# A change to a kernel

A Trainium2 kernel in raw Bass. Each change is traced through the code before it is run; then its result is given, and at the end why.

## The inputs

From the reference program:

~~~python
kernel_name = 'mk_recurrent_d2_jaxref_r8_4d73da'
~~~

The reference program's inputs, by name, type and shape:

~~~text
L0_attn_x: float32 [1, 1024, 256]
L0_attn_w_qkv: float32 [256, 768]
L0_attn_w_out: float32 [256, 256]
L0_attn_ln_scale: float32 [16]
L0_attn_ln_bias: float32 [16]
L0_ffn_gate_W_packed: int32 [2048, 128]
L0_ffn_gate_scales: float32 [2048, 8]
L0_ffn_up_W_packed: int32 [2048, 128]
L0_ffn_up_scales: float32 [2048, 8]
L0_ffn_down_W_packed: int32 [256, 1024]
L0_ffn_down_scales: float32 [256, 64]
L1_attn_Wq: float32 [256, 2048]
L1_attn_Wk: float32 [256, 512]
L1_attn_Wv: float32 [256, 512]
L1_attn_Wo: float32 [2048, 256]
L1_attn_bo: float32 [256]
L1_ffn_router_w: float32 [32, 256]
L1_ffn_expert_bias: float32 [32]
L1_ffn_gate_w: float32 [32, 128, 256]
L1_ffn_up_w: float32 [32, 128, 256]
L1_ffn_down_w: float32 [32, 256, 128]
L1_ffn_shared_gate_w: float32 [128, 256]
L1_ffn_shared_up_w: float32 [128, 256]
L1_ffn_shared_down_w: float32 [256, 128]
~~~

## The kernel

This version passes the check below. Parts that the changes do not touch are left out, as marked.

~~~python
from contextlib import ExitStack
import numpy as np
import concourse.bass as bass
from concourse import mybir
ALU = mybir.AluOpType
ACT = mybir.ActivationFunctionType
F32 = mybir.dt.float32
F32R = mybir.dt.float32r
BF16 = mybir.dt.bfloat16
I32 = mybir.dt.int32
U32 = mybir.dt.uint32
AX_X = mybir.AxisListType.X
P = 128
TOK = 1024
NT = TOK // P
D = 256
NC = D // P
HALF = 512
NHALF = TOK // HALF
# ... lines 20 to 25 stand in the diff
BLK = 32
GELU_C, GELU_K = 0.7978845608028654, 0.044715
H1, G1, D1 = 16, 4, 128
REP = H1 // G1
CAP = 30.0
PAIR = 2
NE, TOPK, ALPHA = 32, 4, 7.0
U1 = NE + 1
OFF = [sum((NT - i) * P for i in range(j)) for j in range(NT + 1)]
TRI = OFF[NT]
def spans(width):
    return [(a, min(a + HALF, width)) for a in range(0, width, HALF)]
def build_program(nc, x_in, wqkv_in, wout_in, lns_in, lnb_in, packed_in, scales_in,
                  wqk_in, wv_in, wo_in, bo_in, rw_in, eb_in, experts_in,
                  ident_in, rope0_in, cos1_in, sin1_in, dist_in, iota_in, out):
    gates_dram = nc.dram_tensor("gates_scratch", (NE, TOK), F32, kind="Internal").ap()
    with ExitStack() as ctx:
        def sem(name):
            return ctx.enter_context(nc.semaphore(name))
        def alloc(scope):
            return lambda name, shape, dt=F32: scope.enter_context(nc.sbuf_tensor(name, shape, dt))
        sb = alloc(ctx)
        ident = sb("ident", [P, P])
        x_tok = sb("x_tok", [P, NT, D])
        xn_tok = sb("xn_tok", [P, NT, D])
# ... lines 51 to 61 left out
        sb = alloc(l0)
        V0 = sb("V0", [P, NT, H0, D0 + 1])
# ... lines 64 to 70 left out
        hv = sb("hv", [P, NT, 2 * H0])
        hsd = sb("hsd", [P, NT, 2 * H0])
        hr = sb("hr", [P, NT, 2 * H0])
# ... lines 74 to 80 stand in the diff
        o_tok = xn_tok
        oT_hi, oT_lo = xT_hi, xT_lo
        l0m = ExitStack()
        sb = alloc(l0m)
# ... lines 85 to 97 left out
        sb = alloc(l0w)
# ... lines 99 to 103 left out
        sb = alloc(l0w)
# ... lines 105 to 112 left out
        sb = alloc(l0a)
        stack = sb("stack", [P, 2, 2, H0, 4, D0])
        QT = sb("QT", [P, H0 // 2, TOK], F32R)
        KT = sb("KT", [P, H0 // 2, TOK], F32R)
        A0 = sb("A0", [P, 2, TRI])
        l0a.close()
        l0.close()
# ... lines 120 to 126 stand in the diff
        sin1 = sb("sin1", [P, TOK])
        dist = sb("dist", [P, TOK])
        wqk = sb("wqk", [P, 2, NC, D1])
        wqk_hi = sb("wqk_hi", [P, 2, NC, D1], F32R)
        wqk_lo = sb("wqk_lo", [P, 2, NC, D1], F32R)
        q_hi = sb("q_hi", [P, 2, TOK], F32R)
        q_lo = sb("q_lo", [P, 2, TOK], F32R)
        k_hi = sb("k_hi", [P, 2, TOK], F32R)
        k_lo = sb("k_lo", [P, 2, TOK], F32R)
# ... lines 136 to 143 stand in the diff
        cT_lo = sb("cT_lo", [P, PAIR, TOK], F32R)
        wo = sb("wo", [P, 2, PAIR, D])
        wo_hi = sb("wo_hi", [P, PAIR, D], F32R)
        wo_lo = sb("wo_lo", [P, PAIR, D], F32R)
# ... lines 148 to 150 left out
        wv_lo = q_lo[:, 1, :].rearrange("p (c n) -> p c n", c=NC)
        rw = sb("rw", [P, NC, NE])
        rw_hi = sb("rw_hi", [P, NC, NE], F32R)
        rw_lo = sb("rw_lo", [P, NC, NE], F32R)
# ... lines 155 to 160 stand in the diff
        r_sum = sb("r_sum", [P, NT, 1])
# ... lines 162 to 164 left out
        sb = alloc(l1b)
# ... lines 166 to 179 left out
        ps = ctx.enter_context(nc.psum_tensor("ps", [P, 8, HALF], F32))
        psf = ps[:, :, :].rearrange("p b n -> p (b n)")
        in_x, in_const, in_wqkv, in_l0c = sem("in_x"), sem("in_const"), sem("in_wqkv"), sem("in_l0c")
        in_wout, in_pk, in_l1c = sem("in_wout"), [sem("in_pk0"), sem("in_pk1")], sem("in_l1c")
        in_wqk, in_wo, in_wv = [sem("in_wqk0"), sem("in_wqk1")], [sem("in_wo0"), sem("in_wo1")], sem("in_wv")
# ... lines 185 to 195 left out
        hvar_ready, hsd_ready = sem("hvar_ready"), sem("hsd_ready")
# ... lines 197 to 203 stand in the diff
        nib_ready, relu_ready, w0_ready, w0_hi_ready, w0_lo_ready = (
            sem("nib_ready"), sem("relu_ready"), sem("w0_ready"), sem("w0_hi_ready"), sem("w0_lo_ready"))
        gu0_copied, square_ready, g0_ready = sem("gu0_copied"), sem("square_ready"), sem("g0_ready")
# ... lines 207 to 209 left out
            sem("gu0_ps"), sem("g2_ready"), sem("inner_ready"), sem("th0_ready"), sem("h0_ready"), sem("dn0_ps"))
# ... lines 211 to 221 stand in the diff
                                                            sem("sp_a"), sem("sp_b"), sem("gates_ready"))
        gT_ps, gT_ready, gates_out = sem("gT_ps"), sem("gT_ready"), sem("gates_out")
# ... lines 224 to 230 left out
        def _(sp):
# ... lines 232 to 236 left out
            for J in range(NJ):
# ... lines 238 to 242 left out
                if J == 1:
                    sp.dma_start(rope0[:], rope0_in).then_inc(in_l0c, 16)
                    sp.dma_start(lns[:, 0, :], to_all(lns_in, D0)).then_inc(in_l0c, 16)
                    sp.dma_start(lns[:, 1, :], to_all(lnb_in, D0)).then_inc(in_l0c, 16)
                    sp.dma_start(wout[:], wout_in.rearrange("(c p) n -> p c n", p=P)).then_inc(in_wout, 16)
            sp.wait_ge(x_ready, NT)
            sp.dma_start(rw[:], rw_in).then_inc(in_router, 16)
            sp.dma_start(ebias[:], to_all(eb_in, NE)).then_inc(in_router, 16)
            sp.dma_start(iota[:], iota_in).then_inc(in_router, 16)
            sp.dma_start(wv, wv_in.rearrange("(p c) n -> p c n", c=NC)).then_inc(in_wv, 16)
            sp.dma_start(cos1[:], cos1_in).then_inc(in_l1c, 16)
            sp.dma_start(sin1[:], sin1_in).then_inc(in_l1c, 16)
            sp.dma_start(dist[:], dist_in).then_inc(in_l1c, 16)
# ... lines 256 to 273 stand in the diff
                if u < NE:
                    if u >= 2:
                        sp.wait_ge(up_ready, 2 * (u - 1))
                    sp.dma_start(pb[:, u % 2], gates_dram[u:u + 1, :].to_broadcast((P, TOK))).then_inc(in_pb[u % 2], 16)
                if u + 3 < U1:
                    sp.wait_ge(e_ready, u + 1)
                    sp.dma_start(eraw[:, u % 3], experts_in[u + 3]).then_inc(in_ew[u % 3], 16)
            for t in range(NT):
                sp.wait_ge(x_ready, NT + t + 1)
                sp.dma_start(out[0, t * P:(t + 1) * P, :], x_tok[:, t, :]).then_inc(out_sent, 16)
            sp.wait_ge(out_sent, 16 * NT)
        @block.tensor
        def _(pe):
# ... lines 287 to 298 left out
            def qkv0():
                pe.wait_ge(wqkv_ready, 1)
                for t in range(NT):
# ... lines 302 to 306 left out
                    tk = slice(t * P, (t + 1) * P)
# ... lines 308 to 322 left out
            def turn_f0(t):
                if t >= 2:
                    pe.wait_ge(g0_ready, t - 1)
                for c in range(NC):
                    last = pe.transpose(ps[:, 6 + t % 2, c * P:(c + 1) * P], f0T[:, c, t * P:(t + 1) * P], ident[:])
                last.then_inc(f_ps, 1)
            def scores0(h, j):
                n = h * NT + j
# ... lines 331 to 358 stand in the diff
                        last = pe.transpose(ps[:, k, i * P:(i + 1) * P], o_tok[:, 4 * half + i, c * P:(c + 1) * P],
                                            ident[:])
# ... lines 361 to 363 left out
                for t in range(NT):
                    if t >= 2:
                        pe.wait_ge(x_ready, t - 1)
                    tk = slice(t * P, (t + 1) * P)
# ... lines 368 to 371 left out
            def gate_up(s, w_hi, w_lo, done):
                half = s % 2
                tk = slice(half * HALF, (half + 1) * HALF)
# ... lines 375 to 406 left out
            for h in range(H0 + 1):
                for j in range(NT):
                    if h < H0:
# ... lines 410 to 415 stand in the diff
            pe.wait_ge(xT_ready, 4 * NC)
            pe.wait_ge(rw_ready, 1)
            for t in range(NT):
                tk = slice(t * P, (t + 1) * P)
# ... lines 420 to 424 left out
            for t in range(NT):
                if t >= 2:
                    pe.wait_ge(v_read, t - 1)
                tk = slice(t * P, (t + 1) * P)
# ... lines 429 to 434 left out
            def side_slot():
# ... lines 436 to 444 stand in the diff
                pe.wait_ge(wqk_ready, n + 1)
                o = side_slot()
                tk = slice(half * HALF, (half + 1) * HALF)
                for c in range(NC):
                    last = mm3(o, wqk_hi[:, n % 2, c], wqk_lo[:, n % 2, c], xT_hi[:, c, tk], xT_lo[:, c, tk],
                               c == 0, c == NC - 1)
                last.then_inc(pj_ps, 1)
# ... lines 452 to 458 stand in the diff
                o = 1024 * (n % 2)
                kk = slice(j * P, (j + 1) * P)
# ... lines 461 to 465 left out
            def context(h, t):
# ... lines 467 to 477 left out
            def turn_context(h, half):
                pe.wait_ge(c_ready, 3 * h + (2 if half == 0 else 3))
                o = side_slot()
                for i in range(4):
                    last = pe.transpose(o[:, i * P:(i + 1) * P], ctx_tok[:, h % 2, 4 * half + i, :], ident[:])
# ... lines 483 to 496 stand in the diff
                    last = pe.transpose(o[0:NE, i * P:(i + 1) * P], r_d[:, 4 * half + i, :], ident[:])
                last.then_inc(gT_ps, 1)
            for step in STEPS1:
                {"project": project, "scores": scores1, "context": context, "turn": turn_context,
                 "out": project_out1, "gates": turn_gates}[step[0]](*step[1:])
            pe.wait_ge(s_added, (H1 // PAIR) * NT)
# ... lines 503 to 527 left out
        def _(act):
# ... lines 529 to 589 left out
            for t in range(NT + 1):
                if t < NT:
# ... lines 592 to 594 left out
                    for m, places in ((0, slice(0, 4, 2)), (1, slice(0, 2))):
                        src = qk_tok[:, t, m * D:(m + 1) * D].rearrange("p (h a d) -> p h a d", h=H0, a=1)
                        act.activation(stack[:, t % 2, m, :, places, :].bitcast(F32R),
                                       src.to_broadcast((P, H0, 2, D0)), ACT.Copy).then_inc(stk_hi, 1)
                if t >= 1:
                    r = t - 1
                    for q in (0, 2):
                        act.wait_ge(stk_ps, 4 * r + q + 1)
                        act.activation((QT, KT)[q // 2][:, 0:4, r * P:(r + 1) * P],
                                       ps[:, q, :].rearrange("p (i n) -> p i n", i=4), ACT.Copy).then_inc(stk_read_act, 1)
                    act.wait_ge(f_ps, t)
# ... lines 606 to 611 stand in the diff
                    act.wait_ge(s0_ps, n + 1)
# ... lines 613 to 623 stand in the diff
                act.activation(oT_hi[:, c, half * HALF:(half + 1) * HALF], ps[:, k, :], ACT.Copy).then_inc(oT_hi_ready, 1)
            layernorm_sd(1)
            act.wait_ge(in_router, 48)
            act.activation(rw_hi[:], rw[:], ACT.Copy).then_inc(rw_hi_ready, 1)
            act.wait_ge(in_wv, 16)
            act.activation(wv_hi, wv, ACT.Copy).then_inc(wv_hi_ready, 1)
            layernorm_hi(1)
            def split_wqk(n):
                act.wait_ge(in_wqk[n % 2], 16 * (n // 2 + 1))
                if n >= 2:
                    act.wait_ge(pj_ps, 2 * (n - 1))
                act.activation(wqk_hi[:, n % 2], wqk[:, n % 2], ACT.Copy).then_inc(wqk_hi_ready, 1)
            def split_wo(m):
                act.wait_ge(in_wo[m % 2], 16 * (m // 2 + 1))
                if m >= 1:
                    act.wait_ge(s_ps, NT * m)
# ... lines 640 to 659 stand in the diff
                act.wait_ge(s1_bias, n + 1)
                act.activation(cap[:, n % 2, 0:w], cap[:, n % 2, 0:w], ACT.Tanh, scale=1.0 / (CAP * float(D1) ** 0.5))\
                    .then_inc(act_step, 1)
                act.wait_ge(act_step, n + 1)
                if j == 0 and h >= 2:
# ... lines 665 to 676 stand in the diff
                    act.activation(r_b[:], r_a[:], ACT.Exp, scale=-1.0).then_inc(sp_a, 1)
                elif part == 1:
                    act.wait_ge(sp_b, 1)
                    act.activation(r_d[:], r_c[:], ACT.Ln).then_inc(sp_a, 1)
                elif part == 2:
# ... lines 682 to 689 stand in the diff
                    act.wait_ge(dn1_ps, 2 * (u - 2))
                act.activation(e_hi[:, u % 3], eraw[:, u % 3], ACT.Copy).then_inc(e_hi_ready, 1)
            act.wait_ge(s_added, (H1 // PAIR) * NT)
# ... lines 693 to 715 left out
        def _(dve):
            steps = [0]
            def link(ins):
                steps[0] += 1
                ins.then_inc(vec, 1)
                dve.wait_ge(vec, steps[0])
# ... lines 722 to 732 left out
            def layernorm_norm(layer):
                dve.wait_ge(sd_ready, layer + 1)
                rsqrt(ln_sd[:], ln_var[:], ln_r[:], ln_t[:])
                for t in range(NT):
                    dve.tensor_scalar(xn_tok[:, t, :], x_tok[:, t, :], ln_mv[:, t, 0:1], ln_r[:, t:t + 1],
                                      ALU.subtract, ALU.mult).then_inc(xn_ready, 1)
            def layernorm_lo(layer):
                for k in range(2 * NHALF):
                    half, c = k // NC, k % NC
                    dve.wait_ge(xT_hi_ready, 4 * layer + k + 1)
# ... lines 743 to 748 stand in the diff
            dve.memset(V0[:, :, :, D0:D0 + 1], 1.0)
# ... lines 750 to 770 left out
            hd = dict(h=2 * H0)
# ... lines 772 to 824 left out
            for t in range(NT + 1):
# ... lines 826 to 834 left out
                if t >= 1:
# ... lines 836 to 839 left out
                                        ps[:, q, :].rearrange("p (i n) -> p i n", i=4)).then_inc(stk_read_dve, 1)
# ... lines 841 to 867 stand in the diff
                dve.wait_ge(oT_hi_ready, k + 1)
                dve.tensor_tensor(oT_lo[:, c, tk], ps[:, k, :], oT_hi[:, c, tk].bitcast(F32), ALU.subtract)\
                    .then_inc(oT_ready, 1)
            for t in range(NT):
# ... lines 872 to 874 left out
                dve.tensor_tensor(x_tok[:, t, :], x_tok[:, t, :], mix0_b[:, t % 2, :], ALU.add).then_inc(x_ready, 1)
# ... lines 876 to 882 left out
            dve.tensor_tensor(wv_lo, wv, wv_hi.bitcast(F32), ALU.subtract).then_inc(wv_ready, 1)
# ... lines 884 to 888 left out
            for t in range(NT):
                dve.wait_ge(v_ps, t + 1)
# ... lines 891 to 919 stand in the diff
                dve.wait_ge(s1_ps, n + 1)
                if n >= 2:
                    dve.wait_ge(s1_exp, n - 1)
                slope = float(np.float32(2.0) ** np.float32(-(h + 1) * 8.0 / H1))
                dve.scalar_tensor_tensor(out=cap[:, n % 2, 0:w], in0=dist[:, 0:w], scalar=slope,
                                         in1=psf[:, 1024 * (n % 2):1024 * (n % 2) + w], op0=ALU.mult, op1=ALU.add)\
                    .then_inc(s1_bias, 1)
            def context(h, r):
# ... lines 928 to 932 left out
                if h >= 2 and r == 0:
                    dve.wait_ge(cT_ps, 2 * (h - 1))
                o = ps[:, 4 + k % 2, 0:tiles * (D1 + 1)].rearrange("p (t d) -> p t d", t=tiles)
                link(dve.reciprocal(c_rden[:, 0:tiles], o[:, :, D1:D1 + 1]))
# ... lines 937 to 946 stand in the diff
                    dve.wait_ge(s_added, NT * m)
                dve.tensor_tensor(s_tok[:, t, :], ps[:, 6 + side_of["out", m, t] % 2, 0:D],
                                  bo[:] if m == 0 else s_tok[:, t, :], ALU.add).then_inc(s_added, 1)
            def router(part):
                if part == 0:
                    dve.wait_ge(sp_a, 1)
                    dve.tensor_scalar(r_c[:], r_b[:], 1.0, None, ALU.add).then_inc(sp_b, 1)
# ... lines 954 to 982 left out
                elif part < 9 + TOPK:
                    k = part - 9
                    it = iota[:].rearrange("p (t e) -> p t e", t=1).to_broadcast((P, NT, NE))
                    dst = r_d if k == 0 else r_c
# ... lines 987 to 989 left out
                else:
                    link(dve.tensor_tensor(r_d[:], r_d[:], r_b[:], ALU.mult))
                    link(dve.tensor_reduce(r_sum[:], r_d[:], AX_X, ALU.add))
                    link(dve.tensor_scalar(r_sum[:], r_sum[:], 1e-20, None, ALU.add))
                    link(dve.reciprocal(r_inv[:], r_sum[:]))
# ... lines 995 to 1007 stand in the diff
# ... lines 1008 to 1028 left out
        def _(pool):
            steps = [0]
            def link(ins):
                steps[0] += 1
                ins.then_inc(pool_step, 1)
                pool.wait_ge(pool_step, steps[0])
            def causal(block_ap, ready, n, done):
                pool.wait_ge(ready, n + 1)
                pool.affine_select(out=block_ap, in_=block_ap, compare_op=ALU.is_ge, fill=0.0, base=0,
                                   pattern=[[1, P]], channel_multiplier=-1).then_inc(done, 1)
            def values0(J, part):
# ... lines 1040 to 1045 left out
                if part == 2:
# ... lines 1047 to 1050 left out
                    for m in range(3):
                        sc = pks[:, J % 2, m:m + 1, :].to_broadcast((P, 2, 2 * P))
                        dst = w0[:, m] if m < 2 else w0_dn[:, J % 3]
# ... lines 1054 to 1070 left out
                    values0(J, part)
# ... lines 1072 to 1080 stand in the diff
                    .then_inc(e_ready, 1)
# ... lines 1082 to 1087 left out
            for s in range(2 * U1 + 1):
# ... lines 1089 to 1100 left out
                    low_h(s - 1)
# ... lines 1102 to 1114 stand in the diff
        todo = []
        if h + 1 < H1:
            at = PROJ.index(("q", h + 1))
            if (h + 1) % REP == 0:
                todo += [("project", at - 1, 0), ("project", at - 1, 1)]
            todo += [("project", at, 0), ("project", at, 1)]
        for j in range(NT):
            if h < H1:
# ... lines 1123 to 1196 stand in the diff
    from concourse import mybir as _mybir
# ... lines 1198 to 1242 left out
    for name, v in feeds.items():
        v = _np.ascontiguousarray(v)
        arrays[f"in_{name}"] = v
        args.append(nc.dram_tensor(f"in_{name}", v.shape, _mybir.dt.from_np(v.dtype), kind="ExternalInput").ap())
# ... lines 1247 to 1250 left out
~~~

## The check

Each version is built for the chip and then run in the instruction-level simulator with its race detector on. The run must end, and the outputs must be finite and agree with the reference within bounds. A version can fail by a data race, a semaphore race, a deadlock, NaN or inf, wrong values, a read of memory that it has not written, or a refusal by the build. The simulator fills memory that was never written with NaN and refuses most reads of bytes that still belong to an earlier tile.

## Change 1, to the kernel above

~~~diff
--- before.py
+++ after.py
@@ -20,6 +20,7 @@
 LN_EPS = 1e-5
 H0, D0 = 16, 16
 STK = 4 * D0
+QUAD = 4
 MLP = 2048
 NJ = MLP // (2 * P)
 U0 = MLP // P
@@ -74,7 +75,8 @@
         ht = sb("ht", [P, NT, 2 * H0])
         hm = sb("hm", [P, 2, 2 * H0])
         lns = sb("lns", [P, 2, D0])
-        o_rden = sb("o_rden", [P, NT, 1])
+        o_raw = sb("o_raw", [P, TOK])
+        o_rden = sb("o_rden", [P, NT, QUAD, 1])
         mix0_a = sb("mix0_a", [P, 2, D])
         mix0_b = sb("mix0_b", [P, 2, D])
         g0_tok = s_tok
@@ -120,7 +122,6 @@
         l1 = ExitStack()
         sb = alloc(l1)
         eraw = sb("eraw", [P, 3, 3, D])
-        gT = sb("gT", [NE, TOK])
         l1a = ExitStack()
         sb = alloc(l1a)
         cos1 = sb("cos1", [P, TOK])
@@ -136,8 +137,8 @@
         V1 = sb("V1", [P, NT, G1, D1 + 1])
         P1 = sb("P1", [P, 2, TRI])
         cap = sb("cap", [P, 2, TOK])
-        swap = sb("swap", [P, HALF])
-        rot = sb("rot", [P, HALF])
+        swap = sb("swap", [P, 2, HALF])
+        rot = sb("rot", [P, 3, HALF])
         c_rden = sb("c_rden", [P, 3, 1])
         ctx_tok = sb("ctx_tok", [P, 2, NT, D1])
         cT_hi = sb("cT_hi", [P, PAIR, TOK], F32R)
@@ -155,6 +156,7 @@
         ebias = sb("ebias", [P, NE])
         iota = sb("iota", [P, NE])
         lg, r_a, r_b, r_c, r_d = (xn_tok[:, i, :].rearrange("p (t e) -> p t e", t=NT) for i in range(5))
+        gT = xn_tok[0:NE, 0:4, :].rearrange("e t n -> e (t n)")
         top = sb("top", [P, NT, 8])
         topi = sb("topi", [P, NT, 8], U32)
         topf = sb("topf", [P, NT, 8])
@@ -197,7 +199,7 @@
         qk_ready, stk_hi, stk_ready, stk_ps, stk_read = (sem("qk_ready"), sem("stk_hi"), sem("stk_ready"),
                                                         sem("stk_ps"), sem("stk_read"))
         s0_ps, s0_sq, s0_four, s0_mask = sem("s0_ps"), sem("s0_sq"), sem("s0_four"), sem("s0_mask")
-        o0_ps, o0_ready = sem("o0_ps"), sem("o0_ready")
+        o0_ps, o0_copied, o0_turned, o0_ready = sem("o0_ps"), sem("o0_copied"), sem("o0_turned"), sem("o0_ready")
         wout_hi_ready, wout_ready = sem("wout_hi_ready"), sem("wout_ready")
         oT_ps, oT_hi_ready, oT_ready = sem("oT_ps"), sem("oT_hi_ready"), sem("oT_ready")
         so_ps, so_read = sem("so_ps"), sem("so_read")
@@ -211,11 +213,11 @@
         fT_ready, f_ps, fth_ready, x_ready = sem("fT_ready"), sem("f_ps"), sem("fth_ready"), sem("x_ready")
         wv_hi_ready, wv_ready, v_ps, v_read = sem("wv_hi_ready"), sem("wv_ready"), sem("v_ps"), sem("v_read")
         wqk_hi_ready, wqk_ready = sem("wqk_hi_ready"), sem("wqk_ready")
-        pj_ps, pj_swap, pj_rot, pj_hi, pj_ready = (sem("pj_ps"), sem("pj_swap"), sem("pj_rot"), sem("pj_hi"),
-                                                  sem("pj_ready"))
+        pj_ps, pj_swap, pj_cos, pj_rot = sem("pj_ps"), sem("pj_swap"), sem("pj_cos"), sem("pj_rot")
+        parts_hi, parts_ready = sem("parts_hi"), sem("parts_ready")
         s1_ps, s1_bias, s1_exp, s1_mask = sem("s1_ps"), sem("s1_bias"), sem("s1_exp"), sem("s1_mask")
         c_ps, c_ready = sem("c_ps"), sem("c_ready")
-        cT_ps, cT_hi_ready, cT_ready = sem("cT_ps"), sem("cT_hi_ready"), sem("cT_ready")
+        cT_ps, cT_read = sem("cT_ps"), sem("cT_read")
         wo_hi_ready, wo_ready = sem("wo_hi_ready"), sem("wo_ready")
         s_ps, s_added = sem("s_ps"), sem("s_added")
         rw_hi_ready, rw_ready, lg_ps, lg_read, sp_a, sp_b, gates_ready = (sem("rw_hi_ready"), sem("rw_ready"), sem("lg_ps"), sem("lg_read"),
@@ -256,18 +258,20 @@
             sp.dma_start(bo[:], to_all(bo_in, D)).then_inc(in_l1c, 16)
             for u in range(3):
                 sp.dma_start(eraw[:, u], experts_in[u]).then_inc(in_ew[u], 16)
+            def load_wo(m):
+                if m >= 2:
+                    sp.wait_ge(wo_ready, m - 1)
+                sp.dma_start(wo[:, m % 2], wo_in[m * PAIR * D1:(m + 1) * PAIR * D1, :].rearrange("(h p) n -> p h n", p=P))\
+                    .then_inc(in_wo[m % 2], 16)
             for n, (kind, i) in enumerate(PROJ):
                 if n >= 2:
                     sp.wait_ge(wqk_ready, n - 1)
                 sp.dma_start(wqk[:, n % 2], wqk_in[n]).then_inc(in_wqk[n % 2], 16)
-                if kind == "q" and i % PAIR == 0:
-                    m = i // PAIR
-                    if m >= 2:
-                        sp.wait_ge(wo_ready, m - 1)
-                    sp.dma_start(wo[:, m % 2], wo_in[i * D1:(i + PAIR) * D1, :].rearrange("(h p) n -> p h n", p=P))\
-                        .then_inc(in_wo[m % 2], 16)
+                if kind == "q" and i % PAIR == 0 and i >= PAIR:
+                    load_wo(i // PAIR - 1)
+            load_wo(H1 // PAIR - 1)
             sp.wait_ge(gT_ready, 2)
-            sp.dma_start(gates_dram, gT[:]).then_inc(gates_out, 16)
+            sp.dma_start(gates_dram, gT).then_inc(gates_out, 16)
             sp.wait_ge(gates_out, 16)
             sp.wait_ge(s_added, (H1 // PAIR) * NT)
             for u in range(U1):
@@ -331,28 +335,38 @@
                 if n == 0:
                     pe.wait_ge(stk_read_act, 2 * NT)
                     pe.wait_ge(stk_read_dve, 2 * NT)
-                if n >= 3:
-                    pe.wait_ge(s0_sq, n - 2)
+                if n >= 2:
+                    pe.wait_ge(s0_sq, n - 1)
                 rows = slice(64 * (h % 2), 64 * (h % 2) + STK)
-                o = 1024 * (n % 3)
+                o = 1024 * (n % 2)
                 for a, e in spans((NT - j) * P):
                     last = pe.matmul(psf[:, o + a:o + e], KT[rows, h // 2, j * P:(j + 1) * P],
                                      QT[rows, h // 2, j * P + a:j * P + e], start=True, stop=True)
                 last.then_inc(s0_ps, 1)
-            def out0(h, t):
-                if t == 0:
-                    pe.wait_ge(g0_ready, NT)
+            def out0(h, j):
+                if j == 0:
+                    if h == 0:
+                        pe.wait_ge(g0_ready, NT)
                     if h >= 2:
-                        pe.wait_ge(o0_ready, h - 1)
-                pe.wait_ge(s0_mask, h * NT + t + 1)
-                for j in range(t + 1):
-                    a = OFF[j] + (t - j) * P
-                    last = pe.matmul(ps[:, 6 + h % 2, 32 * t:32 * t + D0 + 1], A0[:, h % 2, a:a + P],
-                                     V0[:, j, h, :], start=(j == 0), stop=(j == t))
-                if t == NT - 1:
+                        pe.wait_ge(o0_copied, h - 1)
+                    if h % QUAD == 1 and h >= QUAD:
+                        pe.wait_ge(o0_ready, h // QUAD)
+                pe.wait_ge(s0_mask, h * NT + j + 1)
+                for half in range(NHALF):
+                    a, e = max(j * P, half * HALF), (half + 1) * HALF
+                    if a < e:
+                        last = pe.matmul(ps[0:D0 + 1, 4 + 2 * (h % 2) + half, a - half * HALF:HALF], V0[:, j, h, :],
+                                         A0[:, h % 2, OFF[j] + a - j * P:OFF[j] + e - j * P],
+                                         start=(j == 0), stop=(j == 4 * half + 3))
+                if j == NT - 1:
                     last.then_inc(o0_ps, 1)
+            def turn_out0(g):
+                pe.wait_ge(o0_copied, QUAD * (g + 1))
+                for t in range(NT):
+                    last = pe.transpose(psf[:, 3072 + t * P:3072 + (t + 1) * P], o_raw[:, t * P:(t + 1) * P], ident[:])
+                last.then_inc(o0_turned, 1)
             def project_out0():
-                pe.wait_ge(o0_ready, H0)
+                pe.wait_ge(o0_ready, H0 // QUAD)
                 for k in range(2 * NHALF):
                     half, c = k // NC, k % NC
                     for i in range(4):
@@ -410,6 +424,9 @@
                         scores0(h, j)
                     if h >= 1:
                         out0(h - 1, j)
+                    if h >= QUAD and h % QUAD == 1 and j == 3:
+                        turn_out0(h // QUAD - 1)
+            turn_out0(H0 // QUAD - 1)
             project_out0()
             pe.wait_ge(x_ready, NT)
             transpose_x(1)
@@ -436,9 +453,15 @@
                 n = side[0]
                 side[0] += 1
                 if n >= 2:
-                    name, count = side_read(SIDE[n - 2])
-                    pe.wait_ge({"pj_rot": pj_rot, "cT_ready": cT_ready, "s_added": s_added, "gT_ready": gT_ready}[name],
-                               count)
+                    name, a, b = SIDE[n - 2]
+                    if name == "project":
+                        pe.wait_ge(pj_swap, 2 * (2 * a + b + 1))
+                    elif name == "turn":
+                        pe.wait_ge(cT_read, 2 * a + b + 1)
+                    elif name == "out":
+                        pe.wait_ge(s_added, NT * a + b + 1)
+                    else:
+                        pe.wait_ge(gT_ready, b + 1)
                 return ps[:, 6 + n % 2, :]
             side = [0]
             def project(n, half):
@@ -452,7 +475,7 @@
             def scores1(h, j):
                 n = h * NT + j
                 if j == 0:
-                    pe.wait_ge(pj_ready, 2 * (PROJ.index(("q", h)) + 1))
+                    pe.wait_ge(parts_ready, part_of["project", PROJ.index(("q", h)), 1] + 1)
                 if n >= 2:
                     pe.wait_ge(s1_bias, n - 1)
                 g = h // REP
@@ -483,14 +506,14 @@
                 last.then_inc(cT_ps, 1)
             def project_out1(m, t):
                 if t == 0:
-                    pe.wait_ge(cT_ready, 2 * PAIR * (m + 1))
+                    pe.wait_ge(parts_ready, part_of["turn", PAIR * m + PAIR - 1, 1] + 1)
                     pe.wait_ge(wo_ready, m + 1)
                 o = side_slot()
                 tk = slice(t * P, (t + 1) * P)
                 for i in range(PAIR):
                     last = mm3(o[:, 0:D], cT_hi[:, i, tk], cT_lo[:, i, tk], wo_hi[:, i], wo_lo[:, i], i == 0, i == PAIR - 1)
                 last.then_inc(s_ps, 1)
-            def turn_gates(half):
+            def turn_gates(_, half):
                 pe.wait_ge(gates_ready, 1)
                 o = side_slot()
                 for i in range(4):
@@ -606,6 +629,12 @@
                     if r >= 2:
                         act.wait_ge(g0_ready, r - 1)
                     act.activation(mix0_a[:, r % 2, :], ps[:, 6 + r % 2, 0:D], ACT.Tanh, scale=0.5).then_inc(fth_ready, 1)
+            def copy_out0(h):
+                act.wait_ge(o0_ps, h + 1)
+                if h >= QUAD and h % QUAD == 0:
+                    act.wait_ge(o0_turned, h // QUAD)
+                act.activation(o_raw[32 * (h % QUAD):32 * (h % QUAD) + D0 + 1, :],
+                               psf[0:D0 + 1, 2048 + 1024 * (h % 2):3072 + 1024 * (h % 2)], ACT.Copy).then_inc(o0_copied, 1)
             for h in range(H0):
                 for j in range(NT):
                     n = h * NT + j
@@ -613,11 +642,15 @@
                     if j == 0 and h >= 2:
                         act.wait_ge(o0_ps, h - 1)
                     w = (NT - j) * P
-                    act.activation(A0[:, h % 2, OFF[j]:OFF[j] + w], psf[:, 1024 * (n % 3):1024 * (n % 3) + w],
+                    act.activation(A0[:, h % 2, OFF[j]:OFF[j] + w], psf[:, 1024 * (n % 2):1024 * (n % 2) + w],
                                    ACT.Square).then_inc(s0_sq, 1)
+                    if h >= 2 and j == 1:
+                        copy_out0(h - 2)
                 if h == 0:
                     act.wait_ge(in_wout, 16)
                     act.activation(wout_hi[:], wout[:], ACT.Copy).then_inc(wout_hi_ready, 1)
+            copy_out0(H0 - 2)
+            copy_out0(H0 - 1)
             for k in range(2 * NHALF):
                 half, c = k // NC, k % NC
                 act.wait_ge(oT_ps, k + 1)
@@ -640,20 +673,21 @@
                 act.activation(wo_hi[:], wo[:, m % 2], ACT.Copy).then_inc(wo_hi_ready, 1)
             def project(n, half):
                 i = 2 * n + half
-                act.wait_ge(pj_ps, i + 1)
-                if i >= 1:
-                    act.wait_ge(pj_rot, i)
+                act.wait_ge(pj_cos, i + 1)
+                if i >= 2:
+                    act.wait_ge(pj_rot, i - 1)
                 b = ps[:, 6 + side_of["project", n, half] % 2, :]
-                act.activation(swap[0:64, :], b[64:128, :], ACT.Copy).then_inc(pj_swap, 1)
-                act.activation(swap[64:128, :], b[0:64, :], ACT.Copy).then_inc(pj_swap, 1)
-                act.wait_ge(pj_rot, i + 1)
+                act.activation(swap[0:64, i % 2, :], b[64:128, :], ACT.Copy).then_inc(pj_swap, 1)
+                act.activation(swap[64:128, i % 2, :], b[0:64, :], ACT.Copy).then_inc(pj_swap, 1)
+            def project_part(n, half):
+                act.wait_ge(pj_rot, 2 * n + half + 1)
                 kind, hd = PROJ[n]
                 if kind == "q" and hd >= 2:
                     act.wait_ge(s1_ps, NT * (hd - 1))
                 if kind == "k" and hd >= 2:
                     act.wait_ge(s1_ps, NT * REP * (hd - 1))
                 dst = (q_hi if kind == "q" else k_hi)[:, hd % 2, half * HALF:(half + 1) * HALF]
-                act.activation(dst, rot[:], ACT.Copy).then_inc(pj_hi, 1)
+                act.activation(dst, rot[:, part_of["project", n, half] % 3], ACT.Copy).then_inc(parts_hi, 1)
             def scores(h, j):
                 n = h * NT + j
                 w = (NT - j) * P
@@ -665,12 +699,12 @@
                     act.wait_ge(c_ps, 3 * (h - 1))
                 act.activation(P1[:, h % 2, OFF[j]:OFF[j] + w], cap[:, n % 2, 0:w], ACT.Exp, scale=CAP)\
                     .then_inc(s1_exp, 1)
-            def turn(h, half):
-                act.wait_ge(cT_ps, 2 * h + half + 1)
+            def turn_part(h, half):
+                act.wait_ge(cT_read, 2 * h + half + 1)
                 if h >= PAIR:
                     act.wait_ge(s_ps, NT * (h // PAIR))
                 act.activation(cT_hi[:, h % PAIR, half * HALF:(half + 1) * HALF],
-                               ps[:, 6 + side_of["turn", h, half] % 2, :], ACT.Copy).then_inc(cT_hi_ready, 1)
+                               rot[:, part_of["turn", h, half] % 3], ACT.Copy).then_inc(parts_hi, 1)
             def router(part):
                 if part == 0:
                     act.wait_ge(lg_read, 1)
@@ -682,8 +716,8 @@
                     act.wait_ge(sp_b, 2)
                     act.activation(r_b[:], r_a[:], ACT.Sqrt).then_inc(sp_a, 1)
             for step in ACT_STEPS1:
-                {"project": project, "scores": scores, "turn": turn, "split_wqk": split_wqk,
-                 "split_wo": split_wo, "router": router}[step[0]](*step[1:])
+                {"project": project, "project_part": project_part, "scores": scores, "turn_part": turn_part,
+                 "split_wqk": split_wqk, "split_wo": split_wo, "router": router}[step[0]](*step[1:])
             def split_expert(u):
                 act.wait_ge(in_ew[u % 3], 16 * (u // 3 + 1))
                 if u >= 3:
@@ -743,6 +777,7 @@
                     tk = slice(half * HALF, (half + 1) * HALF)
                     dve.tensor_tensor(xT_lo[:, c, tk], ps[:, k, :], xT_hi[:, c, tk].bitcast(F32), ALU.subtract)\
                         .then_inc(xT_ready, 1)
+            dve.memset(o_raw[:], 0.0)
             for i, v in enumerate((-4.0, -12.0, 0.5, 0.0)):
                 last = dve.memset(consts[:, i:i + 1], v)
             last.then_inc(consts_ready, 1)
@@ -841,27 +876,27 @@
                     dve.wait_ge(fth_ready, t)
                     dve.scalar_tensor_tensor(out=g0_tok[:, r, :], in0=mix0_a[:, r % 2, :], scalar=1.0,
                                              in1=ps[:, 6 + r % 2, 0:D], op0=ALU.add, op1=ALU.mult).then_inc(g0_ready, 1)
-            def read_out0(h):
-                dve.wait_ge(o0_ps, h + 1)
-                if h >= 1:
-                    dve.wait_ge(o0_ready, h)
-                o = ps[:, 6 + h % 2, 0:32 * NT].rearrange("p (t d) -> p t d", d=32)
-                link(dve.reciprocal(o_rden[:], o[:, :, D0:D0 + 1]))
-                dve.tensor_tensor(o_tok[:, :, h * D0:(h + 1) * D0], o[:, :, 0:D0], o_rden[:].to_broadcast((P, NT, D0)),
-                                  ALU.mult).then_inc(o0_ready, 1)
+            def read_out0(g):
+                dve.wait_ge(o0_turned, g + 1)
+                if g >= 1:
+                    dve.wait_ge(o0_ready, g)
+                o = psf[:, 3072:4096].rearrange("p (t h d) -> p t h d", t=NT, h=QUAD)
+                link(dve.reciprocal(o_rden[:], o[:, :, :, D0:D0 + 1]))
+                dst = o_tok[:, :, g * QUAD * D0:(g + 1) * QUAD * D0].rearrange("p t (h d) -> p t h d", h=QUAD)
+                dve.tensor_tensor(dst, o[:, :, :, 0:D0], o_rden[:].to_broadcast((P, NT, QUAD, D0)), ALU.mult)\
+                    .then_inc(o0_ready, 1)
             for h in range(H0):
                 for j in range(NT):
                     n = h * NT + j
                     dve.wait_ge(s0_sq, n + 1)
                     a = A0[:, h % 2, OFF[j]:OFF[j + 1]]
                     dve.tensor_tensor(a, a, a, ALU.mult).then_inc(s0_four, 1)
-                    if h >= 2 and j == 1:
-                        read_out0(h - 2)
+                    if h >= QUAD and h % QUAD == 1 and j == 5:
+                        read_out0(h // QUAD - 1)
                 if h == 0:
                     dve.wait_ge(wout_hi_ready, 1)
                     dve.tensor_tensor(wout_lo[:], wout[:], wout_hi[:].bitcast(F32), ALU.subtract).then_inc(wout_ready, 1)
-            read_out0(H0 - 2)
-            read_out0(H0 - 1)
+            read_out0(H0 // QUAD - 1)
             for k in range(2 * NHALF):
                 half, c = k // NC, k % NC
                 tk = slice(half * HALF, (half + 1) * HALF)
@@ -891,29 +926,15 @@
                 dve.tensor_copy(V1[:, t, :, 0:D1], ps[:, 4 + t % 2, :].rearrange("p (g d) -> p g d", g=G1))\
                     .then_inc(v_read, 1)
             dve.wait_ge(in_l1c, 64)
-            def split_wqk(n):
-                dve.wait_ge(wqk_hi_ready, n + 1)
-                dve.tensor_tensor(wqk_lo[:, n % 2], wqk[:, n % 2], wqk_hi[:, n % 2].bitcast(F32), ALU.subtract)\
-                    .then_inc(wqk_ready, 1)
-            def split_wo(m):
-                dve.wait_ge(wo_hi_ready, m + 1)
-                dve.tensor_tensor(wo_lo[:], wo[:, m % 2], wo_hi[:].bitcast(F32), ALU.subtract).then_inc(wo_ready, 1)
             def project(n, half):
                 i = 2 * n + half
                 tk = slice(half * HALF, (half + 1) * HALF)
                 b = ps[:, 6 + side_of["project", n, half] % 2, :]
-                dve.wait_ge(pj_swap, 2 * i + 2)
-                if i >= 1:
-                    dve.wait_ge(pj_hi, i)
-                    dve.wait_ge(pj_ready, i)
-                link(dve.tensor_tensor(rot[:], b, cos1[:, tk], ALU.mult))
-                link(dve.tensor_tensor(swap[:], swap[:], sin1[:, tk], ALU.mult))
-                dve.tensor_tensor(rot[:], rot[:], swap[:], ALU.add).then_inc(pj_rot, 1)
-                dve.wait_ge(pj_hi, i + 1)
-                kind, hd = PROJ[n]
-                hi, lo = ((q_hi, q_lo) if kind == "q" else (k_hi, k_lo))
-                dve.tensor_tensor(lo[:, hd % 2, tk], rot[:], hi[:, hd % 2, tk].bitcast(F32), ALU.subtract)\
-                    .then_inc(pj_ready, 1)
+                dve.wait_ge(pj_ps, i + 1)
+                k = part_of["project", n, half]
+                if k >= 3:
+                    dve.wait_ge(parts_ready, k - 2)
+                dve.tensor_tensor(rot[:, k % 3], b, cos1[:, tk], ALU.mult).then_inc(pj_cos, 1)
             def scores(h, j):
                 n = h * NT + j
                 w = (NT - j) * P
@@ -937,10 +958,11 @@
                 dve.tensor_tensor(ctx_tok[:, h % 2, 3 * r:3 * r + tiles, :], o[:, :, 0:D1],
                                   c_rden[:, 0:tiles].to_broadcast((P, tiles, D1)), ALU.mult).then_inc(c_ready, 1)
             def turn(h, half):
-                tk = slice(half * HALF, (half + 1) * HALF)
-                dve.wait_ge(cT_hi_ready, 2 * h + half + 1)
-                dve.tensor_tensor(cT_lo[:, h % PAIR, tk], ps[:, 6 + side_of["turn", h, half] % 2, :],
-                                  cT_hi[:, h % PAIR, tk].bitcast(F32), ALU.subtract).then_inc(cT_ready, 1)
+                k = part_of["turn", h, half]
+                dve.wait_ge(cT_ps, 2 * h + half + 1)
+                if k >= 3:
+                    dve.wait_ge(parts_ready, k - 2)
+                dve.tensor_copy(rot[:, k % 3], ps[:, 6 + side_of["turn", h, half] % 2, :]).then_inc(cT_read, 1)
             def add_out(m, t):
                 dve.wait_ge(s_ps, NT * m + t + 1)
                 if m >= 1 and t == 0:
@@ -995,13 +1017,13 @@
                     link(dve.tensor_scalar(r_inv[:], r_inv[:], 0.5, None, ALU.mult))
                     dve.tensor_tensor(r_d[:], r_d[:], r_inv[:].to_broadcast((P, NT, NE)), ALU.mult)\
                         .then_inc(gates_ready, 1)
-            def gates(half):
+            def gates(_, half):
                 dve.wait_ge(gT_ps, half + 1)
-                dve.tensor_copy(gT[:, half * HALF:(half + 1) * HALF], ps[0:NE, 6 + side_of["gates", half] % 2, :])\
+                dve.tensor_copy(gT[:, half * HALF:(half + 1) * HALF], ps[0:NE, 6 + side_of["gates", 0, half] % 2, :])\
                     .then_inc(gT_ready, 1)
             for step in DVE_STEPS1:
                 {"project": project, "scores": scores, "turn": turn, "context": context, "out": add_out,
-                 "split_wqk": split_wqk, "split_wo": split_wo, "router": router, "gates": gates}[step[0]](*step[1:])
+                 "router": router, "gates": gates}[step[0]](*step[1:])
             for s in range(2 * U1):
                 b = s % 2
                 dve.wait_ge(gu1_ps, s + 1)
@@ -1072,9 +1094,39 @@
             for h in range(H0):
                 for j in range(NT):
                     causal(A0[:, h % 2, OFF[j]:OFF[j] + P], s0_four, h * NT + j, s0_mask)
-            for h in range(H1):
-                for j in range(NT):
-                    causal(P1[:, h % 2, OFF[j]:OFF[j] + P], s1_exp, h * NT + j, s1_mask)
+            def scores(h, j):
+                causal(P1[:, h % 2, OFF[j]:OFF[j] + P], s1_exp, h * NT + j, s1_mask)
+            def split_wqk(n):
+                pool.wait_ge(wqk_hi_ready, n + 1)
+                pool.tensor_tensor(wqk_lo[:, n % 2], wqk[:, n % 2], wqk_hi[:, n % 2].bitcast(F32), ALU.subtract)\
+                    .then_inc(wqk_ready, 1)
+            def split_wo(m):
+                pool.wait_ge(wo_hi_ready, m + 1)
+                pool.tensor_tensor(wo_lo[:], wo[:, m % 2], wo_hi[:].bitcast(F32), ALU.subtract).then_inc(wo_ready, 1)
+            def project(n, half):
+                i = 2 * n + half
+                r = rot[:, part_of["project", n, half] % 3]
+                pool.wait_ge(pj_swap, 2 * i + 2)
+                if i == 0:
+                    pool.wait_ge(in_l1c, 64)
+                link(pool.tensor_tensor(swap[:, i % 2, :], swap[:, i % 2, :], sin1[:, half * HALF:(half + 1) * HALF],
+                                        ALU.mult))
+                pool.wait_ge(pj_cos, i + 1)
+                pool.tensor_tensor(r, r, swap[:, i % 2, :], ALU.add).then_inc(pj_rot, 1)
+            def low_part(step, hi, lo):
+                pool.wait_ge(parts_hi, part_of[step] + 1)
+                pool.tensor_tensor(lo, rot[:, part_of[step] % 3], hi.bitcast(F32), ALU.subtract).then_inc(parts_ready, 1)
+            def project_part(n, half):
+                kind, hd = PROJ[n]
+                hi, lo = ((q_hi, q_lo) if kind == "q" else (k_hi, k_lo))
+                tk = slice(half * HALF, (half + 1) * HALF)
+                low_part(("project", n, half), hi[:, hd % 2, tk], lo[:, hd % 2, tk])
+            def turn_part(h, half):
+                tk = slice(half * HALF, (half + 1) * HALF)
+                low_part(("turn", h, half), cT_hi[:, h % PAIR, tk], cT_lo[:, h % PAIR, tk])
+            for step in POOL_STEPS1:
+                {"project": project, "project_part": project_part, "scores": scores, "turn_part": turn_part,
+                 "split_wqk": split_wqk, "split_wo": split_wo}[step[0]](*step[1:])
             def low(u):
                 pool.wait_ge(e_hi_ready, u + 1)
                 pool.tensor_tensor(e_lo[:, u % 3], eraw[:, u % 3], e_hi[:, u % 3].bitcast(F32), ALU.subtract)\
@@ -1102,13 +1154,12 @@
                 if s % 2 == 1 and s // 2 + 2 < U1:
                     low(s // 2 + 2)
 ROPE_STEPS = 2 * NT
-ROUTER_ACT = [0, 4, 10]
-ROUTER_DVE = [2, 6, 8, 12] + [14 + 2 * i for i in range(10)]
+ROUTER = {"act": [0, 4, 10], "dve": [2, 6, 8, 12] + [14 + 2 * i for i in range(10)]}
 GATES_AT = 6
 PROJ = [p for g in range(G1) for p in [("k", g)] + [("q", g * REP + i) for i in range(REP)]]
 def schedule():
     steps = []
-    first = [i for i, p in enumerate(PROJ) if p == ("q", 0)][0]
+    first = PROJ.index(("q", 0))
     for n in range(first + 1):
         steps += [("project", n, 0), ("project", n, 1)]
     for h in range(H1 + 1):
@@ -1123,74 +1174,61 @@
                 steps.append(("scores", h, j))
             if h >= 1:
                 steps.append(("context", h - 1, j))
-            if j % 2 == 1 and todo:
+            if todo:
                 steps.append(todo.pop(0))
-            if j == 2 and h >= 2:
-                steps += [("turn", h - 2, 0), ("turn", h - 2, 1)]
-            if j >= 4 and h >= 2 and (h - 2) % PAIR == PAIR - 1:
-                m = (h - 2) // PAIR
-                steps += [("out", m, 2 * (j - 4)), ("out", m, 2 * (j - 4) + 1)]
-            if h == GATES_AT and j in (3, 5):
-                steps.append(("gates", (j - 3) // 2))
+            if h >= 2 and j in (4, 5):
+                steps.append(("turn", h - 2, j - 4))
+            if h >= PAIR + 1 and (h - 2) % PAIR == PAIR - 1 and j >= 6:
+                steps += [("out", (h - 2) // PAIR, 2 * (j - 6)), ("out", (h - 2) // PAIR, 2 * (j - 6) + 1)]
+            if h >= PAIR + 2 and (h - 2) % PAIR == 0 and j < 4:
+                steps.append(("out", (h - 2) // PAIR - 1, 4 + j))
+            if h == GATES_AT and j in (6, 7):
+                steps.append(("gates", 0, j - 6))
     steps += [("turn", H1 - 1, 0), ("turn", H1 - 1, 1)]
     steps += [("out", H1 // PAIR - 1, t) for t in range(NT)]
     return steps
 STEPS1 = schedule()
 SIDE = [s for s in STEPS1 if s[0] in ("project", "turn", "out", "gates")]
 side_of = {s: n for n, s in enumerate(SIDE)}
-def side_read(step):
-    if step[0] == "project":
-        return "pj_rot", 2 * step[1] + step[2] + 1
-    if step[0] == "turn":
-        return "cT_ready", 2 * step[1] + step[2] + 1
-    if step[0] == "gates":
-        return "gT_ready", step[1] + 1
-    return "s_added", NT * step[1] + step[2] + 1
+part_of = {s: n for n, s in enumerate([s for s in STEPS1 if s[0] in ("project", "turn")])}
 def follow(engine):
-    out = [("split_wqk", 0), ("split_wqk", 1), ("split_wo", 0)]
-    later = []
-    router = ROUTER_ACT if engine == "act" else ROUTER_DVE
-    def emit(s):
-        out.append(s)
-        if s[0] == "project" and s[2] == 1 and s[1] + 2 < len(PROJ):
-            out.append(("split_wqk", s[1] + 2))
-    def emit_to(*needed):
-        at = [i for i, s in enumerate(later) if s in needed]
-        for _ in range(max(at) + 1 if at else 0):
-            emit(later.pop(0))
-    for s in STEPS1:
-        if s in side_of and side_of[s] >= 2:
-            emit_to(SIDE[side_of[s] - 2])
-        if s[0] == "scores" and s[2] == 0:
-            emit_to(*[("project", PROJ.index(("q", s[1])), x) for x in (0, 1)])
-        if s[0] == "context" and s[2] % 3 == 0:
-            r = 3 * s[1] + s[2] // 3 - 2
-            emit_to(("context", r // 3, r % 3))
-        if s[0] == "turn":
-            emit_to(*[("context", s[1], x) for x in range(2 if s[2] == 0 else 3)])
-        if s[0] == "out" and s[2] == 0:
-            emit_to(*[("turn", PAIR * s[1] + i, x) for i in range(PAIR) for x in (0, 1)], ("split_wo", s[1]))
-        if s[0] == "scores":
-            emit(s)
-            while later:
-                emit(later.pop(0))
-            if NT * s[1] + s[2] in router:
-                emit(("router", router.index(NT * s[1] + s[2])))
-        elif s[0] == "context":
+    out, later = [], []
+    if engine != "dve":
+        out += [("split_wqk", 0), ("split_wqk", 1)]
+    for n, s in enumerate(STEPS1):
+        name = s[0]
+        if name == "scores" and s[2] == 0:
+            out += later
+            later = []
+        if name == "scores":
+            out.append(s)
+            if engine in ROUTER and NT * s[1] + s[2] in ROUTER[engine]:
+                out.append(("router", ROUTER[engine].index(NT * s[1] + s[2])))
+        elif name == "context":
             if engine == "dve" and (s[2] % 3 == 2 or s[2] == NT - 1):
-                later.append(("context", s[1], s[2] // 3))
-        elif s[0] in ("out", "gates"):
+                out.append(("context", s[1], s[2] // 3))
+        elif name in ("project", "turn"):
+            if engine == "dve" or name == "project":
+                out.append(s)
+            if engine != "dve":
+                later.append((name + "_part", *s[1:]))
+                if name == "project" and s[2] == 1 and s[1] + 2 < len(PROJ):
+                    later.append(("split_wqk", s[1] + 2))
+                if s == ("turn", 0, 0):
+                    later.append(("split_wo", 0))
+        elif name in ("out", "gates"):
             if engine == "dve":
-                later.append(s)
-            if s[0] == "out" and s[2] == NT - 1 and s[1] + 1 < H1 // PAIR:
+                out.append(s)
+            elif name == "out" and s[2] == NT - 1 and s[1] + 1 < H1 // PAIR:
                 later.append(("split_wo", s[1] + 1))
-        else:
-            later.append(s)
-    while later:
-        emit(later.pop(0))
+        if name == "scores" or not any(x[0] == "scores" for x in STEPS1[:n]) or \
+                not any(x[0] == "scores" for x in STEPS1[n:]):
+            out += later
+            later = []
     return out
 ACT_STEPS1 = follow("act")
 DVE_STEPS1 = follow("dve")
+POOL_STEPS1 = follow("pool")
 def kernel(**inputs):
     import numpy as _np
     import concourse.bacc as _bacc
~~~

### Trace

1. Hunks in order.
- QUAD=4. `o_raw` [P,1024] is added (4096 B) and `o_rden` becomes [P,NT,4,1].
- `gT` moves from its own tensor onto `xn_tok[0:32, 0:4]`. `swap` gets 2 slots and `rot` 3.
- New semaphores are `o0_copied`, `o0_turned`, `pj_cos`, `parts_hi`, `parts_ready` and `cT_read`. `pj_hi`, `pj_ready`, `cT_hi_ready` and `cT_ready` go.
- sp: the `wo` loads come later, through `load_wo`.
- pe: scores0 uses two PSUM pairs (banks 0-3). `out0` is transposed into banks 4/5 or 6/7, and `turn_out0` writes banks 6/7. `side_slot` and the part waits change.
- act: `copy_out0`, `project`/`project_part` and `turn_part`.
- dve: memset of `o_raw`, `read_out0` per group, cos product only, `turn` as a copy, `gates(_, half)`.
- pool: low parts, sin product, weight splits, and masks interleaved with them.
- Schedule: turns at j=4,5, outs at j=6,7 and next j<4, a new `follow`, and `part_of`.

2. Does `out0` compute the same sum? lhsT is `V0[:, j, h, :]` (17 columns) and rhs is A0 from `OFF[j]+a-j*P`, giving [17, queries]. At j=0 both halves write 512 columns with start=True. At j=1 half 0 writes columns 128..512. At j=4 half 0 has a=512, e=512 and is skipped. Half 1 ends at j=7. Each j=0 start covers its whole bank, so later writes find set bits. Stop falls at j=3 and j=7; the PSUM page says last_mm has no effect. Each mask wait covers block j, and pool's mask follows `s0_four`, so the off-diagonal part is complete too.

3. Banks 4-7 in layer 0. Head 0 waits `g0_ready` NT, which also orders the mix reads of banks 6/7, since DVE waited `fth_ready`. The earlier users of banks 4/5 are in left-out lines.
- Heads 0,2 use 4/5 and heads 1,3 use 6/7. out0(2) waits `o0_copied`≥1, out0(3) waits ≥2.
- turn_out0(0) is issued at loop h=5, j=3, and waits `o0_copied`≥4, so copy(3) has left banks 6/7.
- out0(5,0), in loop 6, waits `o0_copied`≥4 and `o0_ready`≥1: DVE has read the turn.
- out0(13) waits `o0_ready`≥3, for turn 2 issued in loop 13.
- The last turn waits 16 copies, and `project_out0` waits `o0_ready`≥4.
- Scores: n≥2 waits `s0_sq`≥n-1, so square n-2 is finished before its pair is reused.

4. Can that loop lock? ACT copy_out0(3) comes after square (5,1) and needs `o0_ps`≥4, from PE loop 4. copy_out0(4) comes in loop 6 and needs `o0_turned`≥1, which PE issued in loop 5. DVE read_out0(0) comes after quartic (5,5), and PE issues scores0(5,5) without needing that read. copy(12), in loop 14, needs turned≥3, from PE loop 13. It advances.

5. `o_raw` contents. Copies fill rows 32q..32q+16; the rest come from `dve.memset(o_raw[:], 0.0)`, before `consts_ready` and long before the first copy, which is reached through `s0_sq` and `o0_ps`. The ACT write starts at partitions 0/32/64/96 with 17 rows. Overwriting for head 4 waits `o0_turned`; heads 5-7 follow on the same engine. After transposing, column 32q+d of block t is head q, value d, matching `(t h d)` with h=4, d=32; d=16 is the denominator. Operands have three free dims, the form the Trainium skill's page on DVE scalar operands gives for tensor_tensor (three 3-D patterns). `link` orders the reciprocal before the multiply.

6. `gT` over `xn_tok` slots 0..3: these hold `lg, r_a, r_b, r_c`; `r_d` is slot 4, which PE still transposes. The router's last DVE part is at index 32 (h=4), gates at h=6, j=6,7, and `gates_ready` precedes the PE turn. So nothing live is overwritten. sp reads after `gT_ready`≥2. Later users of `xn_tok` in left-out lines are not judged.

7. Space. Layer 1 changes by -4096+2048+4096 = +2048 B. Printed layer-1 tensors: eraw 9216, cos/sin/dist 12288, wqk three 6144, q/k 32768, V1 16512, P1 36864, cap 8192, swap 4096, rot 6144, ctx_tok 8192, cT 16384, wo three 8192, rw three 768, ebias and iota 256, tops 768. That is 166784. With ident, x_tok and xn_tok (16896), and if the left-out `s_tok`, `xT_hi`, `xT_lo` are 8192 each and bo 1024, the sum is 209280 plus a few hundred. The limit is about 212992. It fits by roughly 3 KiB, though unseen tensors enter. Layer 0 grows 4192 B and its total cannot be formed.

8. `rot` slots. DVE part k waits `parts_ready`≥k-2, so part k-3 is finished by pool, whose low pass waits `parts_hi`. Are counts and order alike on all engines? `later` is a FIFO in STEPS1 order, so `parts_hi`, `parts_ready` and `part_of` agree. For k=3, `parts_ready`≥1 is right.
- Chain for a project: DVE cos, `pj_cos`; ACT swaps; pool sin (linked); pool add, `pj_rot`; ACT hi; pool low. Every handover has a wait, pool to pool included: the add returns through ACT before the low reads it.
- `swap`: ACT i waits `pj_rot`≥i-1, so i-2 has been consumed.

9. Side banks 6/7. For a project two slots back, PE waits `pj_swap`≥2(2a+b+1); ACT had waited `pj_cos`, so DVE's read is finished, and the two readers never share the bank at once. Turn uses `cT_read`, out `s_added`, gates `gT_ready`≥b+1, and all tuples have three fields.

10. Reused operands. cT_hi for head 2 waits `s_ps`≥8; out(0,7) is at h=4, j=3, and turn(2,0) at h=4, j=4. q_hi for head hd waits `s1_ps`≥8(hd-1). Pool's low writes come behind `parts_hi`, inheriting these. `wv_lo` shares `q_lo[:,1]`: the first pool low is behind `pj_cos`, which DVE issues only after all `v_ps` waits. `wqk_lo` on pool is behind ACT's hi, behind a DMA issued after `x_ready` NT, so no layer-0 bytes are live.

11. Deadlock in layer 1. Between two scores there is at most one project or turn (todo pops at j=0..3, turns at 4,5), and its part is flushed after the next scores. Start: parts are flushed at once, so scores1(0,0)'s wait for `parts_ready`≥4 is met. Middle: out(0,0) at h=3, j=6 waits turn(1,1)'s part, flushed after scores(3,6), already issued on PE. End: h=16 has no scores, so each item is flushed at once; turn(15,1)'s part comes before out(7,0).
- sp: load_wo(2), after wqk 8, waits `wo_ready`≥1; split_wo(0) is at h=2, its data sent with q2. load_wo(4), at q10, waits split_wo(2), at h=6; the next wqk is needed only at h=10. load_wo(7) waits ≥6, from h=12. No cycle.
- ctx_tok: context head h waits `cT_ps`≥2(h-1), i.e. turn(h-2), one loop earlier.

12. Operands on pool: every new one is in SBUF, fp32 with F32R outputs, as `low(u)` does with `e_lo`; none touches PSUM. ACT and DVE alone read the side banks. `in_l1c` is waited before pool reads `sin1`.

13. Weighing: no fault was found. The riskiest new access is `turn_out0` writing banks 6/7 between odd heads; `pe.wait_ge(o0_copied, QUAD * (g + 1))` closes its front and `pe.wait_ge(o0_ready, h // QUAD)` its back. What remains open is space and the left-out lines. The forecast is a pass.

Verdict before the run: it passes the check (chance of passing: 87 in 100).

### Result

The version passed the check.

## Why change 1 passed

A near version failed with a data race:

~~~text
PsumBankConflict: PSUM bank conflict (core 0): Activation READ(ps) and the earlier DVE READ(ps) both use PSUM bank 6, partitions 64-95, and nothing orders them: the earlier instruction is DVE instruction #525 and engine Activation is only synchronized with DVE instructions through #524.
Prior Instruction I-9166 : DVE TensorTensor wait:S[pj_ps]>=1 out=[dt.float32@rot_set:[[1536, 128], [1, 512]]] in=[dt.float32@ps_set+3072:[[4096, 128], [1, 512]], dt.float32@cos1_set:[[1024, 128], [1, 512]]] op=AluOpType.mult  update:S[pj_cos]++1
[cut]
~~~

From that version to this one:

~~~diff
--- before.py
+++ after.py
@@ -259,14 +259,16 @@
             for u in range(3):
                 sp.dma_start(eraw[:, u], experts_in[u]).then_inc(in_ew[u], 16)
+            def load_wo(m):
+                if m >= 2:
+                    sp.wait_ge(wo_ready, m - 1)
+                sp.dma_start(wo[:, m % 2], wo_in[m * PAIR * D1:(m + 1) * PAIR * D1, :].rearrange("(h p) n -> p h n", p=P))\
+                    .then_inc(in_wo[m % 2], 16)
             for n, (kind, i) in enumerate(PROJ):
                 if n >= 2:
                     sp.wait_ge(wqk_ready, n - 1)
                 sp.dma_start(wqk[:, n % 2], wqk_in[n]).then_inc(in_wqk[n % 2], 16)
-                if kind == "q" and i % PAIR == 0:
-                    m = i // PAIR
-                    if m >= 2:
-                        sp.wait_ge(wo_ready, m - 1)
-                    sp.dma_start(wo[:, m % 2], wo_in[i * D1:(i + PAIR) * D1, :].rearrange("(h p) n -> p h n", p=P))\
-                        .then_inc(in_wo[m % 2], 16)
+                if kind == "q" and i % PAIR == 0 and i >= PAIR:
+                    load_wo(i // PAIR - 1)
+            load_wo(H1 // PAIR - 1)
             sp.wait_ge(gT_ready, 2)
             sp.dma_start(gates_dram, gT).then_inc(gates_out, 16)
@@ -454,5 +456,4 @@
                     name, a, b = SIDE[n - 2]
                     if name == "project":
-                        pe.wait_ge(pj_cos, 2 * a + b + 1)
                         pe.wait_ge(pj_swap, 2 * (2 * a + b + 1))
                     elif name == "turn":
@@ -673,5 +674,5 @@
             def project(n, half):
                 i = 2 * n + half
-                act.wait_ge(pj_ps, i + 1)
+                act.wait_ge(pj_cos, i + 1)
                 if i >= 2:
                     act.wait_ge(pj_rot, i - 1)
@@ -1194,5 +1195,5 @@
     out, later = [], []
     if engine != "dve":
-        out += [("split_wqk", 0), ("split_wqk", 1), ("split_wo", 0)]
+        out += [("split_wqk", 0), ("split_wqk", 1)]
     for n, s in enumerate(STEPS1):
         name = s[0]
@@ -1214,4 +1215,6 @@
                 if name == "project" and s[2] == 1 and s[1] + 2 < len(PROJ):
                     later.append(("split_wqk", s[1] + 2))
+                if s == ("turn", 0, 0):
+                    later.append(("split_wo", 0))
         elif name in ("out", "gates"):
             if engine == "dve":
~~~

The delicate place is `project` in layer 1, where DVE and Activation both read one side bank. DVE forms the cos product from `b`. Activation then copies `b[64:128, :]` and `b[0:64, :]` into `swap`. The passing version makes Activation wait `act.wait_ge(pj_cos, i + 1)`, and `pj_cos` rises when DVE's read completes, so the two reads cannot overlap.

The near version had `act.wait_ge(pj_ps, i + 1)`. That orders Activation behind PE only, and DVE waits for the same `pj_ps`. Its message shows this: DVE's I-9166 waits `S[pj_ps]>=1`, reads `ps_set+3072` (bank 6) and updates `pj_cos`, while Activation is synchronised only through DVE #524, one short of #525. The Activation reader is likely the first copy, from `b[64:128, :]`, since partitions 64-95 are named.

The rule comes from the message and from the Trainium skill's PSUM page, where two reading engines on one bank and quadrant also collide. On a chip the near version would risk error 1004 and wrong reads (not run).

Because `pj_swap` now follows `pj_cos`, `side_slot` can drop its own `pj_cos` wait and still cover both readers.

The trace in hindsight. The forecast was right. Step 9 decided it: Activation "had waited `pj_cos`", so "the two readers never share the bank at once".

Step 11 has one false claim: "the next wqk is needed only at h=10". The load after q10 is q11, PROJ index 14. Its `split_wqk` is queued after project 12 (q9), in loop h=8, so Activation waits for it there. `load_wo(4)` needs `wo_ready`≥3, supplied at h=6, so no cycle follows.

Step 12 is too broad in saying that every new pool operation has F32R outputs: in pool's `project` the sin product writes `swap` and the sum writes `rot`, and both tensors are allocated as plain F32. Nothing in the verdict rests on it.

Step 13 ranks `turn_out0` as the riskiest access; the near run points to the `project` reads.

Step 7's total assumed sizes for `s_tok`, `xT_hi`, `xT_lo` and `bo`. The pass settles that space doubt, and the left-out users of banks 4/5 and `xn_tok` as far as the simulator checks.

To carry over. When a change lets two engines read one PSUM bank after the same matmul, check that one reader waits on the other's completion semaphore, not merely on the producer's, and that the wait freeing the bank covers both.
